# Two-layer graph residual-norm kernel: odd first-layer result blocks held in SBUF for the second layer, with block-sized scratch tensors merged

A Trainium2 kernel in raw Bass, reviewed for correctness before it was run.

## The reference

~~~python
import numpy as np
import jax
import jax.numpy as jnp
def _softmax(x, axis=-1):
    return jax.nn.softmax(x, axis=axis)
def _gelu(x):
    return jax.nn.gelu(x, approximate=True)
def _silu(x):
    return jax.nn.silu(x)
def _sigmoid(x):
    return jax.nn.sigmoid(x)
def _layernorm(x, axis=-1, eps=1e-05):
    m = jnp.mean(x, axis=axis, keepdims=True)
    v = jnp.var(x, axis=axis, keepdims=True)
    return (x - m) / jnp.sqrt(v + eps)
def _scatter_add(tgt, idx, src, axis=0):
    return tgt.at[idx].add(src)
def _segment_sum(src, seg, n):
    return jax.ops.segment_sum(src, seg, n)
kernel_name = 'mk_adj_resnorm_d2_adj_r2_ef6337'
def setup_inputs(seed: int=0):
    np.random.seed(seed)
    _w = jnp.asarray
    def _rec_inputs():
        import jax
        import jax.numpy as jnp
        _gk = jax.random.key(seed)
        x = -0.0005207 + 1.001 * jax.random.normal(jax.random.fold_in(_gk, 1), (8192, 128), jnp.float32)
        _a = jax.random.bernoulli(jax.random.fold_in(_gk, 2), 0.00195312, (8192, 8192))
        _a = jnp.logical_or(_a, jnp.swapaxes(_a, -1, -2))
        _a = jnp.logical_or(_a, jnp.eye(8192, dtype=bool))
        _af = _a.astype(jnp.float32)
        _af = _af * jax.random.uniform(jax.random.fold_in(_gk, 3), (8192, 8192), jnp.float32, 0.05, 1)
        adj = _af
        return (x, adj)
    x, adj = _rec_inputs()
    def _L0_gnn_setup():
        import jax, jax.numpy as jnp
        import numpy as np
        ALPHA = 0.1
        N, F = (8192, 128)
        key = jax.random.key(seed)
        k1, k2, k3 = jax.random.split(key, 3)
        x = jax.random.normal(k1, (N, F), dtype=jnp.float32)
        adj = jax.random.uniform(k2, (N, N), dtype=jnp.float32)
        h = jax.random.normal(k3, (N, F), dtype=jnp.float32)
        return {'x': x, 'adj': adj, 'h': h}
    _L0_gnn_all = _L0_gnn_setup()
    _L0_gnn_in = {k: v for k, v in _L0_gnn_all.items() if k in ('h',)}
    del _L0_gnn_all
    def _L1_gnn_setup():
        import jax, jax.numpy as jnp
        import numpy as np
        OVERFLOW_MARGIN = 1e-08
        N, D, OUT = (4096, 128, 128)
        key = jax.random.key(seed)
        k1, k2, k3 = jax.random.split(key, 3)
        values = jax.random.normal(k1, (N, D), dtype=jnp.float32)
        adjacency = jax.random.uniform(k2, (N, N), dtype=jnp.float32)
        W = jax.random.normal(k3, (D, OUT), dtype=jnp.float32) * 0.05
        b = jnp.zeros((OUT,), dtype=jnp.float32)
        return {'values': values, 'adjacency': adjacency, 'W': W, 'b': b}
    _L1_gnn_all = _L1_gnn_setup()
    _L1_gnn_in = {k: v for k, v in _L1_gnn_all.items() if k in ('W', 'b')}
    del _L1_gnn_all
    return {'x': x, 'adj': adj, 'L0_gnn_h': _L0_gnn_in['h'], 'L1_gnn_W': _L1_gnn_in['W'], 'L1_gnn_b': _L1_gnn_in['b']}
def reference(x, adj, L0_gnn_h, L1_gnn_W, L1_gnn_b):
    import jax
    import jax.numpy as jnp
    def _L0_gnn_ref(x, adj, h):
        import jax, jax.numpy as jnp
        import numpy as np
        ALPHA = 0.1
        N, F = (8192, 128)
        return (1.0 - ALPHA) * (adj @ x) + ALPHA * h
    def _L1_gnn_ref(values, adjacency, W, b):
        import jax, jax.numpy as jnp
        import numpy as np
        OVERFLOW_MARGIN = 1e-08
        N, D, OUT = (4096, 128, 128)
        fc_sc = values @ W + b
        d = jnp.sum(adjacency, axis=1)
        d_inv_sqrt = 1.0 / (jnp.sqrt(d) + OVERFLOW_MARGIN)
        laplacian = adjacency * d_inv_sqrt[:, None] * d_inv_sqrt[None, :]
        return laplacian @ fc_sc
    x = _layernorm(x + _L0_gnn_ref(x, adj, L0_gnn_h), axis=-1)
    x = _layernorm(x + _L1_gnn_ref(x, adj, L1_gnn_W, L1_gnn_b), axis=-1)
    return x
_drawn_inputs = setup_inputs
def setup_inputs(seed=0):
    import zlib
    import numpy as np
    out = dict(_drawn_inputs(seed))
    spreads = {'L1_gnn_b': (0.0, 0.1)}
    factors = {}
    for name, (base, spread) in spreads.items():
        noise = np.random.default_rng([zlib.crc32(name.encode()), seed]).standard_normal(out[name].shape)
        drawn = base * np.exp(spread * noise) if base else spread * noise
        out[name] = jnp.asarray(drawn.astype(out[name].dtype))
    for name, factor in factors.items():
        out[name] = (out[name] * factor).astype(out[name].dtype)
    return out
~~~

## The kernel before

This version passed the check below.

~~~python
from contextlib import ExitStack
import concourse.bass as bass
from concourse import mybir
F32 = mybir.dt.float32
F32R = mybir.dt.float32r
ACT = mybir.ActivationFunctionType
ALU = mybir.AluOpType
AX_X = mybir.AxisListType.X
P = 128
QUAD = 32
QUADS = P // QUAD
ROWS = 512
GROUPS = ROWS // QUAD
TILES = ROWS // P
CHUNK_SLICES = 8
RING = 4
BATCH = 4
SPLITS = BATCH - 1
TURNED = 4
PARTS = 2
LN_EPS = 1e-5
OVERFLOW_MARGIN = 1e-8
ALPHA = 0.1
def bass_adj_resnorm(nc, x, adj, h, w, b, out):
    N, F = x.shape
    assert F == P and N % (QUADS * QUAD * CHUNK_SLICES) == 0
    QCOLS = N // QUADS
    SLICES = QCOLS // QUAD
    CHUNKS = SLICES // CHUNK_SLICES
    CCOLS = CHUNK_SLICES * QUAD
    BATCHES = SLICES // BATCH
    PER_CHUNK = CHUNK_SLICES // BATCH
    BLOCKS = N // ROWS
    PAIRS = BLOCKS // 2
    PIECE = CHUNK_SLICES
    PIECES = CHUNKS
    assert CHUNKS % RING == 0 and BATCHES % TURNED == 0 and BLOCKS % 2 == 0 and PER_CHUNK == 2
    FULLS = SLICES // BATCH
    SLOT_USES = CHUNKS // RING
    LOAD = 16 * QUADS
    HELD = RING // 2
    TURN_ORDER = [*range(CHUNKS - RING, CHUNKS - HELD), *range(CHUNKS - RING), *range(CHUNKS - HELD, CHUNKS)]
    def chunk_at(p, turn):
        return TURN_ORDER[p] if turn else p
    def slot_at(p, turn):
        if not turn:
            return p % RING
        return p % HELD if p < CHUNKS - HELD else p % RING
    def batch_at(k, turn):
        return chunk_at(k // PER_CHUNK, turn) * PER_CHUNK + k % PER_CHUNK
    def rows_of(g, layer):
        if layer == 1:
            return g
        return BLOCKS - 1 if isinstance(g, int) and g == BLOCKS else g - BLOCKS - 1
    def by_vector(k):
        return k % 2 == 0
    adj_v = adj.rearrange("(k g r) c -> k r g c", g=GROUPS, r=QUAD)
    x_v = x.rearrange("(k p t) f -> k p t f", t=TILES, p=P)
    h_v = h.rearrange("(k p t) f -> k p t f", t=TILES, p=P)
    out_v = out.rearrange("(k p t) f -> k p t f", t=TILES, p=P)
    x1_d = nc.dram_tensor("x1_scratch", (N, F), F32).ap()
    y_d = nc.dram_tensor("y_scratch", (N, F), F32).ap()
    x1_v = x1_d.rearrange("(k p t) f -> k p t f", t=TILES, p=P)
    y_v = y_d.rearrange("(k p t) f -> k p t f", t=TILES, p=P)
    with ExitStack() as ctx:
        def sb(name, shape, dt=F32):
            return ctx.enter_context(nc.sbuf_tensor(name, shape, dt))
        def psum(name, shape):
            return ctx.enter_context(nc.psum_tensor(name, shape, F32))
        def sem(name):
            return ctx.enter_context(nc.semaphore(name))
        adj_in = sb("adj_in", [P, RING, GROUPS, CCOLS])
        turned = [sb(f"turned{t}", [P, SPLITS if by_vector(t) else BATCH, ROWS]) for t in range(TURNED)]
        high = sb("high", [P, PARTS, SPLITS, ROWS], F32R)
        low = sb("low", [P, PARTS, SPLITS, ROWS], F32R)
        op_full = sb("op_full", [P, FULLS, F])
        op_split = sb("op_split", [P, FULLS * SPLITS, 2, F], F32R)
        stage = sb("stage", [P, 2, PIECE, F])
        x_sum = sb("x_sum", [P, 2, PIECE])
        acc_sb = sb("acc_sb", [P, ROWS])
        resid = sb("resid", [P, TILES, F])
        h_nat = sb("h_nat", [P, TILES, F])
        xh = sb("xh", [P, TILES, F])
        pre = sb("pre", [P, TILES, F])
        normed = sb("normed", [P, TILES, F])
        x1T = sb("x1T", [P, ROWS])
        fc = sb("fc", [P, TILES, F])
        y = sb("y", [P, TILES, F])
        junk = sb("junk", [P, TILES, F])
        w_sb = sb("w_sb", [P, F])
        b_sb = sb("b_sb", [P, F])
        ident = sb("ident", [P, P])
        eps_sb = sb("eps_sb", [P, 1])
        last_col = sb("last_col", [P, TILES])
        deg_root = sb("deg_root", [P, TILES])
        dinv = sb("dinv", [P, TILES])
        dinv_all = sb("dinv_all", [P, BLOCKS * TILES])
        bn = sb("bn", [P, TILES, 6])
        fence = sb("fence", [P, 1])
        meanvar = sb("meanvar", [P, TILES, 2])
        std = sb("std", [P, TILES])
        rstd = sb("rstd", [P, TILES])
        shift = sb("shift", [P, TILES])
        acc = [psum(f"acc{i}", [P, ROWS]) for i in range(2)]
        turned_ps = [psum(f"turned_ps{i}", [P, ROWS]) for i in range(2)]
        nat = psum("nat", [P, TILES, F])
        x1T_ps = psum("x1T_ps", [P, ROWS])
        fc_ps = psum("fc_ps", [P, TILES, F])
        acc_rows = acc_sb[:, :].rearrange("f (p t) -> f t p", t=TILES)
        adj_loaded = [sem(f"adj_loaded{s}") for s in range(RING)]
        op_loaded = [sem(f"op_loaded{s}") for s in range(2)]
        const_loaded = sem("const_loaded")
        ident_zero = sem("ident_zero")
        ident_ready = sem("ident_ready")
        eps_ready = sem("eps_ready")
        x_summed = sem("x_summed")
        x_shift_ready = sem("x_shift_ready")
        x_shifted = sem("x_shifted")
        x_centred = sem("x_centred")
        op_high = sem("op_high")
        op_full_ready = sem("op_full_ready")
        x_low = sem("x_low")
        y_low = sem("y_low")
        turned_ready = sem("turned_ready")
        turned_ps_ready = sem("turned_ps_ready")
        high_ready = sem("high_ready")
        high_ps_ready = sem("high_ps_ready")
        low_ready = sem("low_ready")
        low_ps_ready = sem("low_ps_ready")
        highs_used = sem("highs_used")
        multiplied = sem("multiplied")
        acc_copied = sem("acc_copied")
        nat_ready = sem("nat_ready")
        resid_loaded = sem("resid_loaded")
        h_loaded = sem("h_loaded")
        last_col_ready = sem("last_col_ready")
        xh_ready = sem("xh_ready")
        dinv_cur = sem("dinv_cur")
        scaled = sem("scaled")
        pre_ready = sem("pre_ready")
        deg_shift = sem("deg_shift")
        dinv_ready = sem("dinv_ready")
        dinv_kept = sem("dinv_kept")
        bn_ready = sem("bn_ready")
        stats_ready = sem("stats_ready")
        std_ready = sem("std_ready")
        rstd_ready = sem("rstd_ready")
        shift_ready = sem("shift_ready")
        normed_ready = sem("normed_ready")
        normed_stored = sem("normed_stored")
        x1T_ready = sem("x1T_ready")
        x1T_copied = sem("x1T_copied")
        fc_done = sem("fc_done")
        fc_ready = sem("fc_ready")
        y_ready = sem("y_ready")
        y_stored = sem("y_stored")
        def walk(eng, pair):
            pair(0, 1, None)
            with eng.Fori(1, PAIRS - 1) as i:
                pair(i, 1, 1)
            pair(PAIRS - 1, 1, 1)
            pair(PAIRS, 2, 1)
            with eng.Fori(PAIRS + 1, 2 * PAIRS - 1) as i:
                pair(i, 2, 2)
            pair(2 * PAIRS - 1, 2, 2)
        def load_adj(eng, quads, rows, c, slot):
            for a in quads:
                cols = slice(a * QCOLS + c * CCOLS, a * QCOLS + (c + 1) * CCOLS)
                eng.dma_start(adj_in[a * QUAD:(a + 1) * QUAD, slot, :, :],
                              adj_v[rows, :, :, cols]).then_inc(adj_loaded[slot], 16)
        def load_stage(eng, source, p, q):
            for a in range(QUADS):
                rows = slice(a * QCOLS + q * PIECE * QUAD, a * QCOLS + (q + 1) * PIECE * QUAD)
                eng.dma_start(stage[a * QUAD:(a + 1) * QUAD, p % 2, :, :],
                              source[rows, :].rearrange("(s c) f -> c s f", c=QUAD)
                              ).then_inc(op_loaded[p % 2], 16)
        block = ctx.enter_context(nc.Block())
        @block.sync
        def _(sp):
            def load_op(source, p, q):
                sp.wait_ge(op_full_ready, p - 1)
                if p - 2 < PIECES:
                    sp.wait_ge(x_low, p - 1)
                else:
                    sp.wait_ge(y_low, p - 1 - PIECES)
                load_stage(sp, source, p, q)
            def load_y(p):
                q = chunk_at(p, True)
                sp.wait_ge(y_stored, 16 * (BLOCKS - BLOCKS // QUADS + (q * CCOLS) // ROWS + 1))
                load_op(y_d, PIECES + p, q)
            def load_chunk(g, rows, c):
                sp.wait_ge(turned_ready, g * BATCHES + PER_CHUNK * (c - RING + 1))
                load_adj(sp, (0, 1), rows, c, slot_at(c, False))
            def load_resid(g, rows, layer):
                if not (isinstance(g, int) and g == 0):
                    sp.wait_ge(pre_ready, g)
                if layer == 1:
                    sp.dma_start(resid[:, :, :], x_v[rows]).then_inc(resid_loaded, 16)
                    sp.dma_start(h_nat[:, :, :], h_v[rows]).then_inc(h_loaded, 16)
                else:
                    if isinstance(g, int) and g == BLOCKS:
                        sp.wait_ge(normed_stored, 16 * BLOCKS)
                    sp.dma_start(resid[:, :, :], x1_v[rows]).then_inc(resid_loaded, 16)
            def first_block():
                load_stage(sp, x, 0, 0)
                load_adj(sp, (0, 1), 0, 0, 0)
                sp.dma_start(w_sb[:, :], w).then_inc(const_loaded, 16)
                sp.dma_start(b_sb[:, :], b.rearrange("(a n) -> a n", a=1).to_broadcast((P, F))
                             ).then_inc(const_loaded, 16)
                load_adj(sp, (0, 1), 0, 1, 1)
                for c in range(2, RING):
                    load_op(x, c, c)
                    load_adj(sp, (0, 1), 0, c, c)
                for c in range(RING, CHUNKS):
                    load_op(x, c, c)
                    load_chunk(0, 0, c)
                    if c == CHUNKS - 2:
                        load_resid(0, 0, 1)
            def turn_block():
                for p in range(HELD):
                    load_y(p)
                for p in range(HELD, CHUNKS - HELD):
                    load_y(p)
                    sp.wait_ge(turned_ready, BLOCKS * BATCHES + PER_CHUNK * (p - HELD + 1))
                    load_adj(sp, (0, 1), rows_of(BLOCKS, 2), chunk_at(p, True), slot_at(p, True))
                load_chunk(BLOCKS + 1, rows_of(BLOCKS + 1, 2), 0)
                for p in range(CHUNKS - HELD, CHUNKS):
                    load_y(p)
                load_resid(BLOCKS, rows_of(BLOCKS, 2), 2)
            def pair(i, layer, before):
                for par in range(2):
                    g = 2 * i + par
                    rows = rows_of(g, layer)
                    peeled = before != layer and par == 0
                    if peeled:
                        first_block() if layer == 1 else turn_block()
                        continue
                    for c in range(CHUNKS):
                        if not (before != layer and layer == 2 and c == 0):
                            load_chunk(g, rows, c)
                        if c == CHUNKS - 2:
                            load_resid(g, rows, layer)
            walk(sp, pair)
            sp.wait_ge(normed_stored, 16 * 2 * BLOCKS)
        @block.vector
        def _(dve):
            def centre(q):
                s = q % 2
                dve.wait_ge(op_loaded[s], 16 * QUADS * (q // 2 + 1))
                nc.vector.tensor_reduce(x_sum[:, s, :], stage[:, s, :, :], AX_X, ALU.add).then_inc(x_summed, 1)
                dve.wait_ge(x_summed, q + 1)
                nc.vector.tensor_scalar(x_sum[:, s, :], x_sum[:, s, :], -1.0 / F, None,
                                        ALU.mult).then_inc(x_shift_ready, 1)
                dve.wait_ge(x_shift_ready, q + 1)
                nc.vector.tensor_tensor(stage[:, s, :, :], stage[:, s, :, :],
                                        x_sum[:, s, :].unsqueeze(2).to_broadcast((P, PIECE, F)),
                                        ALU.add).then_inc(x_shifted, 1)
                dve.wait_ge(x_shifted, q + 1)
                nc.vector.memset(stage[:, s, :, F - 1], 1.0).then_inc(x_centred, 1)
            def finish(k, g, layer):
                if k == 4 and layer == 1:
                    dve.wait_ge(resid_loaded, 16 * (g + 1))
                    dve.wait_ge(h_loaded, 16 * (g + 1))
                    nc.vector.scalar_tensor_tensor(xh[:, :, :], h_nat[:, :, :], ALPHA, resid[:, :, :],
                                                   ALU.mult, ALU.add).then_inc(xh_ready, 1)
                    dve.wait_ge(xh_ready, g + 1)
                    dve.wait_ge(last_col_ready, g + 1)
                    nc.vector.scalar_tensor_tensor(pre[:, :, 0:F - 1], nat[:, :, 0:F - 1], 1.0 - ALPHA,
                                                   xh[:, :, 0:F - 1], ALU.mult, ALU.add)
                    nc.vector.scalar_tensor_tensor(pre[:, :, F - 1], last_col[:, :], 1.0 - ALPHA,
                                                   xh[:, :, F - 1], ALU.mult, ALU.add).then_inc(pre_ready, 1)
                    nc.vector.tensor_scalar(deg_root[:, :], deg_root[:, :], OVERFLOW_MARGIN, None,
                                            ALU.add).then_inc(deg_shift, 1)
                    dve.wait_ge(deg_shift, g + 1)
                    nc.vector.reciprocal(dinv[:, :], deg_root[:, :]).then_inc(dinv_ready, 1)
                    dve.wait_ge(dinv_ready, g + 1)
                    nc.vector.tensor_copy(dinv_all[:, bass.ts(g, TILES)], dinv[:, :]).then_inc(dinv_kept, 1)
                if k == 4 and layer == 2:
                    dve.wait_ge(resid_loaded, 16 * (g + 1))
                    dve.wait_ge(scaled, g - BLOCKS + 1)
                    nc.vector.tensor_tensor(pre[:, :, :], xh[:, :, :], resid[:, :, :],
                                            ALU.add).then_inc(pre_ready, 1)
                if k == 5:
                    dve.wait_ge(pre_ready, g + 1)
                    for t in range(TILES):
                        last = nc.vector.bn_stats(bn[:, t, :], pre[:, t, :])
                    last.then_inc(bn_ready, 1)
                    dve.wait_ge(bn_ready, g + 1)
                    nc.vector.tensor_copy(fence[:, :], bn[:, 0, 0:1])
                    for t in range(TILES):
                        last = nc.vector.bn_aggr(meanvar[:, t, :], bn[:, t, :])
                    last.then_inc(stats_ready, 1)
                if k == 6:
                    dve.wait_ge(std_ready, g + 1)
                    nc.vector.reciprocal(rstd[:, :], std[:, :]).then_inc(rstd_ready, 1)
                    dve.wait_ge(rstd_ready, g + 1)
                    nc.vector.scalar_tensor_tensor(shift[:, :], meanvar[:, :, 0], -1.0, rstd[:, :],
                                                   ALU.mult, ALU.mult).then_inc(shift_ready, 1)
                if k == 9 and layer == 1:
                    dve.wait_ge(fc_done, g + 1)
                    nc.vector.tensor_tensor(fc[:, :, :], fc_ps[:, :, :],
                                            b_sb[:, :].unsqueeze(1).to_broadcast((P, TILES, F)),
                                            ALU.add).then_inc(fc_ready, 1)
            def y_low_part(p):
                q = chunk_at(p, True)
                dve.wait_ge(op_high, PIECES + p + 1)
                splits = slice(q * PER_CHUNK * SPLITS, (q + 1) * PER_CHUNK * SPLITS)
                lows = op_split[:, splits, 1, :].rearrange("p (k s) f -> p k s f", s=SPLITS)
                highs = op_split[:, splits, 0, :].bitcast(F32).rearrange("p (k s) f -> p k s f", s=SPLITS)
                raws = stage[:, p % 2, :, :].rearrange("p (k s) f -> p k s f", s=BATCH)[:, :, 1:BATCH, :]
                nc.vector.tensor_tensor(lows, raws, highs, ALU.subtract).then_inc(y_low, 1)
            def low_of_psum(n, k, even):
                dve.wait_ge(high_ps_ready, even + 1)
                if not (isinstance(n, int) and n < PARTS):
                    dve.wait_ge(multiplied, n - PARTS + 1)
                nc.vector.tensor_tensor(low[:, k % PARTS, SPLITS - 1, :], turned_ps[k // 2 % 2][:, :],
                                        high[:, k % PARTS, SPLITS - 1, :].bitcast(F32),
                                        ALU.subtract).then_inc(low_ps_ready, 1)
            def pair(i, layer, before):
                for par in range(2):
                    g = 2 * i + par
                    first = before is None and par == 0
                    turn = before is not None and before != layer and par == 0
                    for k in range(BATCHES):
                        n = g * BATCHES + k
                        even = g * (BATCHES // 2) + k // 2
                        c = k // PER_CHUNK
                        slot = slot_at(c, turn)
                        if k % PER_CHUNK == 0 and not turn:
                            use = g * SLOT_USES + c // RING + 1
                            if layer == 2 and slot >= HELD:
                                use = use - SLOT_USES
                            dve.wait_ge(adj_loaded[slot], use * LOAD)
                        if k % PER_CHUNK == 0 and turn and HELD <= c < CHUNKS - HELD:
                            dve.wait_ge(adj_loaded[slot], (g * SLOT_USES + c // HELD) * LOAD)
                        if not (first and k < TURNED):
                            dve.wait_ge(highs_used, n - TURNED + 1)
                            dve.wait_ge(low_ready, n - TURNED + 1)
                        s0 = k % PER_CHUNK * BATCH
                        m = BATCH - 1 if by_vector(k) else BATCH
                        view = adj_in[:, slot, :, :].rearrange("p g (s c) -> p s g c", c=QUAD)
                        nc.vector.transpose(
                            turned[k % TURNED][:, :, :].rearrange("p s (g r) -> p s g r", r=QUAD),
                            view[:, s0:s0 + m, :, :]).then_inc(turned_ready, 1)
                        if by_vector(k):
                            nc.vector.transpose(turned_ps[k // 2 % 2][:, :].rearrange("p (g r) -> p g r", r=QUAD),
                                                view[:, s0 + m, :, :]).then_inc(turned_ps_ready, 1)
                        else:
                            low_of_psum(n - 1, k - 1, even)
                        if turn and k % PER_CHUNK == 0:
                            y_low_part(k // PER_CHUNK)
                        if first and k % 2 == 1 and 2 + k // 2 < PIECES:
                            centre(2 + k // 2)
                        if par == 1:
                            finish(k, g - 1, layer)
                        elif before is not None:
                            finish(k, g - 1, before)
            nc.vector.memset(eps_sb[:, :], LN_EPS).then_inc(eps_ready, 1)
            centre(0)
            centre(1)
            walk(dve, pair)
            for k in range(BATCHES):
                finish(k, 2 * BLOCKS - 1, 2)
        @block.scalar
        def _(act):
            def prepare(piece):
                s, q = piece % 2, chunk_at(piece % PIECES, piece >= PIECES)
                if piece < PIECES:
                    act.wait_ge(x_centred, piece + 1)
                else:
                    act.wait_ge(op_loaded[s], 16 * QUADS * (piece // 2 + 1))
                    act.wait_ge(multiplied, (BLOCKS - 1) * BATCHES + PER_CHUNK * (q + 1))
                view = stage[:, s, :, :].rearrange("p (k s) f -> p k s f", s=BATCH)
                nc.scalar.copy(op_full[:, q * PER_CHUNK:(q + 1) * PER_CHUNK, :], view[:, :, 0, :]).then_inc(op_full_ready, 1)
                splits = slice(q * PER_CHUNK * SPLITS, (q + 1) * PER_CHUNK * SPLITS)
                nc.scalar.copy(op_split[:, splits, 0, :].rearrange("p (k s) f -> p k s f", s=SPLITS),
                               view[:, :, 1:BATCH, :]).then_inc(op_high, 1)
            def finish(k, g, layer, par):
                if k == 1:
                    act.wait_ge(multiplied, (g + 1) * BATCHES)
                    nc.scalar.copy(acc_sb[:, :], acc[par][:, :]).then_inc(acc_copied, 1)
                if k == 3:
                    act.wait_ge(nat_ready, g + 1)
                if k == 3 and layer == 1:
                    for t in range(TILES):
                        nc.scalar.activation(junk[:, t, 0:F - 1], nat[:, t, 0:F - 1], ACT.Copy, scale=-1.0,
                                             accum_out=last_col[:, t:t + 1])
                    nc.scalar.activation(deg_root[:, :], nat[:, :, F - 1], ACT.Sqrt).then_inc(last_col_ready, 1)
                if k == 3 and layer == 2:
                    act.wait_ge(dinv_kept, BLOCKS)
                    nc.scalar.copy(dinv[:, :], dinv_all[:, bass.ts(rows_of(g, 2), TILES)]).then_inc(dinv_cur, 1)
                    act.wait_ge(dinv_cur, g - BLOCKS + 1)
                    for t in range(TILES):
                        last = nc.scalar.activation(xh[:, t, :], nat[:, t, :], ACT.Copy, scale=dinv[:, t:t + 1])
                    last.then_inc(scaled, 1)
                if k == 5:
                    act.wait_ge(stats_ready, g + 1)
                    nc.scalar.activation(std[:, :], meanvar[:, :, 1], ACT.Sqrt,
                                         bias=eps_sb[:, 0:1]).then_inc(std_ready, 1)
                if k == 6:
                    act.wait_ge(shift_ready, g + 1)
                    if not (isinstance(g, int) and g == 0):
                        act.wait_ge(normed_stored, 16 * g)
                    for t in range(TILES):
                        last = nc.scalar.activation(normed[:, t, :], pre[:, t, :], ACT.Identity,
                                                    bias=shift[:, t:t + 1], scale=rstd[:, t:t + 1])
                    last.then_inc(normed_ready, 1)
                    act.wait_ge(normed_ready, g + 1)
                    rows = (x1_v if layer == 1 else out_v)[rows_of(g, layer)]
                    act.dma_start(rows, normed[:, :, :]).then_inc(normed_stored, 16)
                if k == 7 and layer == 1:
                    act.wait_ge(x1T_ready, g + 1)
                    nc.scalar.copy(x1T[:, :], x1T_ps[:, :]).then_inc(x1T_copied, 1)
                if k == 9 and layer == 1:
                    act.wait_ge(fc_ready, g + 1)
                    if not (isinstance(g, int) and g == 0):
                        act.wait_ge(y_stored, 16 * g)
                    for t in range(TILES):
                        last = nc.scalar.activation(y[:, t, :], fc[:, t, :], ACT.Copy, scale=dinv[:, t:t + 1])
                    last.then_inc(y_ready, 1)
                    act.wait_ge(y_ready, g + 1)
                    act.dma_start(y_v[g], y[:, :, :]).then_inc(y_stored, 16)
            def pair(i, layer, before):
                for par in range(2):
                    g = 2 * i + par
                    first = before is None and par == 0
                    turn = before is not None and before != layer and par == 0
                    for k in range(BATCHES):
                        n = g * BATCHES + k
                        even = g * (BATCHES // 2) + k // 2
                        parts = slice(0, SPLITS - 1 if by_vector(k) else SPLITS)
                        if turn and (k == 0 or k % PER_CHUNK == 1 and k // PER_CHUNK + 1 < PIECES):
                            prepare(PIECES + (k + 1) // PER_CHUNK)
                        if not (first and k < PARTS):
                            act.wait_ge(highs_used, n - PARTS + 1)
                            act.wait_ge(low_ready, n - PARTS + 1)
                            if by_vector(k):
                                act.wait_ge(low_ps_ready, even)
                        act.wait_ge(turned_ready, n + 1)
                        nc.scalar.copy(high[:, k % PARTS, parts, :],
                                       turned[k % TURNED][:, 1:, :]).then_inc(high_ready, 1)
                        if by_vector(k):
                            act.wait_ge(turned_ps_ready, even + 1)
                            nc.scalar.copy(high[:, k % PARTS, SPLITS - 1, :],
                                           turned_ps[k // 2 % 2][:, :]).then_inc(high_ps_ready, 1)
                        if first and k < RING - 2:
                            load_adj(act, (2, 3), 0, 2 + k, 2 + k)
                        if first and k % 2 == 1 and 2 + k // 2 < PIECES:
                            prepare(2 + k // 2)
                        if k % PER_CHUNK == PER_CHUNK - 1:
                            p = k // PER_CHUNK
                            before_turn = isinstance(g, int) and g == BLOCKS - 1
                            final = isinstance(g, int) and g == 2 * BLOCKS - 1
                            if turn and p + HELD < CHUNKS - HELD:
                                load_adj(act, (2, 3), rows_of(g, layer), chunk_at(p + HELD, True),
                                         slot_at(p, True))
                            elif not turn and p + RING < CHUNKS:
                                load_adj(act, (2, 3), rows_of(g, layer), p + RING, p % RING)
                            elif not (before_turn or final):
                                c = p + RING - CHUNKS
                                load_adj(act, (2, 3), rows_of(g + 1, layer), c, c)
                        if par == 1:
                            finish(k, g - 1, layer, 0)
                        elif before is not None:
                            finish(k, g - 1, before, 1)
            load_stage(act, x, 1, 1)
            load_adj(act, (2, 3), 0, 0, 0)
            load_adj(act, (2, 3), 0, 1, 1)
            act.wait_ge(eps_ready, 1)
            prepare(0)
            prepare(1)
            walk(act, pair)
            for k in range(BATCHES):
                finish(k, 2 * BLOCKS - 1, 2, 1)
        @block.gpsimd
        def _(pool):
            def prepare(q):
                s = q % 2
                pool.wait_ge(op_high, q + 1)
                splits = slice(q * PER_CHUNK * SPLITS, (q + 1) * PER_CHUNK * SPLITS)
                view = op_split[:, splits, :, :].rearrange("p (k s) h f -> p k s h f", s=SPLITS)
                for k in range(PER_CHUNK):
                    last = nc.gpsimd.tensor_tensor(view[:, k, :, 1, :],
                                                   stage[:, s, k * BATCH + 1:(k + 1) * BATCH, :],
                                                   view[:, k, :, 0, :].bitcast(F32), ALU.subtract)
                last.then_inc(x_low, 1)
            def pair(i, layer, before):
                for par in range(2):
                    g = 2 * i + par
                    first = before is None and par == 0
                    turn = before is not None and before != layer and par == 0
                    for k in range(BATCHES):
                        n = g * BATCHES + k
                        parts = slice(0, SPLITS - 1 if by_vector(k) else SPLITS)
                        pool.wait_ge(high_ready, n + 1)
                        if not (first and k < PARTS):
                            pool.wait_ge(multiplied, n - PARTS + 1)
                        nc.gpsimd.tensor_tensor(low[:, k % PARTS, parts, :], turned[k % TURNED][:, 1:, :],
                                                high[:, k % PARTS, parts, :].bitcast(F32),
                                                ALU.subtract).then_inc(low_ready, 1)
                        if first and k % 2 == 1 and 2 + k // 2 < PIECES:
                            prepare(2 + k // 2)
            nc.gpsimd.memset(ident[:, :], 0.0).then_inc(ident_zero, 1)
            pool.wait_ge(ident_zero, 1)
            nc.gpsimd.affine_select(out=ident[:, :], in_=ident[:, :], compare_op=ALU.not_equal, fill=1.0, base=0,
                                    pattern=[[-1, P]], channel_multiplier=1).then_inc(ident_ready, 1)
            prepare(0)
            prepare(1)
            walk(pool, pair)
        @block.tensor
        def _(pe):
            def finish(k, g, layer):
                if k == 1:
                    pe.wait_ge(acc_copied, g + 1)
                    for t in range(TILES):
                        last = nc.tensor.transpose(nat[:, t, :], acc_rows[:, t, :], ident[:, :])
                    last.then_inc(nat_ready, 1)
                if k == 6 and layer == 1:
                    pe.wait_ge(normed_ready, g + 1)
                    for t in range(TILES):
                        last = nc.tensor.transpose(x1T_ps[:, t * P:(t + 1) * P], normed[:, t, :], ident[:, :])
                    last.then_inc(x1T_ready, 1)
                if k == 7 and layer == 1:
                    pe.wait_ge(x1T_copied, g + 1)
                    for t in range(TILES):
                        last = nc.tensor.matmul(fc_ps[:, t, :], x1T[:, t * P:(t + 1) * P], w_sb[:, :],
                                                start=True, stop=True)
                    last.then_inc(fc_done, 1)
            def highs(n, k, kc, even, to):
                pe.wait_ge(turned_ready, n + 1)
                nc.tensor.matmul(to, op_full[:, kc, :], turned[k % TURNED][:, 0, :], start=k == 0, stop=False)
                pe.wait_ge(high_ready, n + 1)
                for s in range(SPLITS):
                    if s == SPLITS - 1 and by_vector(k):
                        pe.wait_ge(high_ps_ready, even + 1)
                    for part in (1, 0):
                        last = nc.tensor.matmul(to, op_split[:, kc * SPLITS + s, part, :], high[:, k % PARTS, s, :],
                                                start=False, stop=False)
                last.then_inc(highs_used, 1)
            def lows(n, k, kc, even, to):
                pe.wait_ge(low_ready, n + 1)
                for s in range(SPLITS):
                    if s == SPLITS - 1 and by_vector(k):
                        pe.wait_ge(low_ps_ready, even + 1)
                    last = nc.tensor.matmul(to, op_split[:, kc * SPLITS + s, 0, :], low[:, k % PARTS, s, :],
                                            start=False, stop=k == BATCHES - 1 and s == SPLITS - 1)
                last.then_inc(multiplied, 1)
            def pair(i, layer, before):
                for par in range(2):
                    g = 2 * i + par
                    first = before is None and par == 0
                    turn = before is not None and before != layer and par == 0
                    for k in range(BATCHES):
                        n = g * BATCHES + k
                        even = g * (BATCHES // 2) + k // 2
                        if first and k % PER_CHUNK == 0:
                            pe.wait_ge(op_full_ready, k // PER_CHUNK + 1)
                            pe.wait_ge(x_low, k // PER_CHUNK + 1)
                        if turn and k % PER_CHUNK == 0:
                            pe.wait_ge(op_full_ready, PIECES + k // PER_CHUNK + 1)
                            pe.wait_ge(y_low, k // PER_CHUNK + 1)
                        highs(n, k, batch_at(k, turn), even, acc[par][:, :])
                        if k > 0:
                            lows(n - 1, k - 1, batch_at(k - 1, turn), even, acc[par][:, :])
                        elif not first:
                            lows(n - 1, BATCHES - 1, BATCHES - 1, even - 1, acc[1 - par][:, :])
                        if par == 1:
                            finish(k, g - 1, layer)
                        elif before is not None:
                            finish(k, g - 1, before)
            pe.wait_ge(ident_ready, 1)
            pe.wait_ge(const_loaded, 32)
            walk(pe, pair)
            lows(2 * BLOCKS * BATCHES - 1, BATCHES - 1, BATCHES - 1, 0, acc[1][:, :])
            for k in range(BATCHES):
                finish(k, 2 * BLOCKS - 1, 2)
_INS = ['x', 'adj', 'L0_gnn_h', 'L1_gnn_W', 'L1_gnn_b']
def kernel(**inputs):
    import numpy as _np
    import concourse.bacc as _bacc
    from concourse import mybir as _mybir
    from concourse.bass_utils import run_bass_kernel_spmd as _run
    nc = _bacc.Bacc("TRN2", target_bir_lowering=False, num_devices=1)
    arrays, args = {}, []
    for name in _INS:
        a = _np.ascontiguousarray(inputs[name])
        arrays[f"in_{name}_dram"] = a
        args.append(nc.dram_tensor(f"in_{name}_dram", a.shape, _mybir.dt.from_np(a.dtype), kind="ExternalInput").ap())
    out = nc.dram_tensor("out_0_dram", inputs["x"].shape, _mybir.dt.float32, kind="ExternalOutput").ap()
    bass_adj_resnorm(nc, *args, out)
    r = _run(nc, [arrays], core_ids=[0])
    return r.results[0]["out_0_dram"]
~~~

## The change

The change keeps seven of the sixteen first-layer result blocks on chip in `x1_kept`, so that they are neither stored to `x1_scratch` nor reloaded as the second layer's residual. To make room it drops five block-sized buffers. `pre` now also holds h and the scaled aggregate, `y` also serves as the discard output and the biased product, and `acc_sb` also holds the transposed block. Waits and counts on `normed_stored` and `resid_loaded` are rewritten for the smaller number of transfers.

~~~diff
--- before.py
+++ after.py
@@ -47,8 +47,15 @@
             return p % RING
         return p % HELD if p < CHUNKS - HELD else p % RING
     def batch_at(k, turn):
         return chunk_at(k // PER_CHUNK, turn) * PER_CHUNK + k % PER_CHUNK
+    KEPT = PAIRS - 1
+    def kept_at(i, par, layer, before):
+        if par == 0 and layer == 1 and before == 1:
+            return i - 1
+        if par == 1 and layer == 2 and before == 2:
+            return i - PAIRS - 1
+        return None
     def rows_of(g, layer):
         if layer == 1:
             return g
         return BLOCKS - 1 if isinstance(g, int) and g == BLOCKS else g - BLOCKS - 1
@@ -78,16 +85,12 @@
         stage = sb("stage", [P, 2, PIECE, F])
         x_sum = sb("x_sum", [P, 2, PIECE])
         acc_sb = sb("acc_sb", [P, ROWS])
         resid = sb("resid", [P, TILES, F])
-        h_nat = sb("h_nat", [P, TILES, F])
-        xh = sb("xh", [P, TILES, F])
         pre = sb("pre", [P, TILES, F])
         normed = sb("normed", [P, TILES, F])
-        x1T = sb("x1T", [P, ROWS])
-        fc = sb("fc", [P, TILES, F])
         y = sb("y", [P, TILES, F])
-        junk = sb("junk", [P, TILES, F])
+        x1_kept = sb("x1_kept", [P, KEPT * TILES, F])
         w_sb = sb("w_sb", [P, F])
         b_sb = sb("b_sb", [P, F])
         ident = sb("ident", [P, P])
         eps_sb = sb("eps_sb", [P, 1])
@@ -147,8 +150,9 @@
         rstd_ready = sem("rstd_ready")
         shift_ready = sem("shift_ready")
         normed_ready = sem("normed_ready")
         normed_stored = sem("normed_stored")
+        x1_is_kept = sem("x1_is_kept")
         x1T_ready = sem("x1T_ready")
         x1T_copied = sem("x1T_copied")
         fc_done = sem("fc_done")
         fc_ready = sem("fc_ready")
@@ -195,12 +199,14 @@
                 if not (isinstance(g, int) and g == 0):
                     sp.wait_ge(pre_ready, g)
                 if layer == 1:
                     sp.dma_start(resid[:, :, :], x_v[rows]).then_inc(resid_loaded, 16)
-                    sp.dma_start(h_nat[:, :, :], h_v[rows]).then_inc(h_loaded, 16)
+                    if not (isinstance(g, int) and g == 0):
+                        sp.wait_ge(normed_ready, g)
+                    sp.dma_start(pre[:, :, :], h_v[rows]).then_inc(h_loaded, 16)
                 else:
                     if isinstance(g, int) and g == BLOCKS:
-                        sp.wait_ge(normed_stored, 16 * BLOCKS)
+                        sp.wait_ge(normed_stored, 16 * (BLOCKS - KEPT))
                     sp.dma_start(resid[:, :, :], x1_v[rows]).then_inc(resid_loaded, 16)
             def first_block():
                 load_stage(sp, x, 0, 0)
                 load_adj(sp, (0, 1), 0, 0, 0)
@@ -237,12 +243,12 @@
                         continue
                     for c in range(CHUNKS):
                         if not (before != layer and layer == 2 and c == 0):
                             load_chunk(g, rows, c)
-                        if c == CHUNKS - 2:
+                        if c == CHUNKS - 2 and (layer == 1 or par == 1):
                             load_resid(g, rows, layer)
             walk(sp, pair)
-            sp.wait_ge(normed_stored, 16 * 2 * BLOCKS)
+            sp.wait_ge(normed_stored, 16 * (2 * BLOCKS - KEPT))
         @block.vector
         def _(dve):
             def centre(q):
                 s = q % 2
@@ -256,31 +262,36 @@
                                         x_sum[:, s, :].unsqueeze(2).to_broadcast((P, PIECE, F)),
                                         ALU.add).then_inc(x_shifted, 1)
                 dve.wait_ge(x_shifted, q + 1)
                 nc.vector.memset(stage[:, s, :, F - 1], 1.0).then_inc(x_centred, 1)
-            def finish(k, g, layer):
+            def finish(k, g, layer, i, kept):
                 if k == 4 and layer == 1:
                     dve.wait_ge(resid_loaded, 16 * (g + 1))
                     dve.wait_ge(h_loaded, 16 * (g + 1))
-                    nc.vector.scalar_tensor_tensor(xh[:, :, :], h_nat[:, :, :], ALPHA, resid[:, :, :],
+                    nc.vector.scalar_tensor_tensor(pre[:, :, :], pre[:, :, :], ALPHA, resid[:, :, :],
                                                    ALU.mult, ALU.add).then_inc(xh_ready, 1)
                     dve.wait_ge(xh_ready, g + 1)
                     dve.wait_ge(last_col_ready, g + 1)
                     nc.vector.scalar_tensor_tensor(pre[:, :, 0:F - 1], nat[:, :, 0:F - 1], 1.0 - ALPHA,
-                                                   xh[:, :, 0:F - 1], ALU.mult, ALU.add)
+                                                   pre[:, :, 0:F - 1], ALU.mult, ALU.add)
                     nc.vector.scalar_tensor_tensor(pre[:, :, F - 1], last_col[:, :], 1.0 - ALPHA,
-                                                   xh[:, :, F - 1], ALU.mult, ALU.add).then_inc(pre_ready, 1)
+                                                   pre[:, :, F - 1], ALU.mult, ALU.add).then_inc(pre_ready, 1)
                     nc.vector.tensor_scalar(deg_root[:, :], deg_root[:, :], OVERFLOW_MARGIN, None,
                                             ALU.add).then_inc(deg_shift, 1)
                     dve.wait_ge(deg_shift, g + 1)
                     nc.vector.reciprocal(dinv[:, :], deg_root[:, :]).then_inc(dinv_ready, 1)
                     dve.wait_ge(dinv_ready, g + 1)
                     nc.vector.tensor_copy(dinv_all[:, bass.ts(g, TILES)], dinv[:, :]).then_inc(dinv_kept, 1)
                 if k == 4 and layer == 2:
-                    dve.wait_ge(resid_loaded, 16 * (g + 1))
                     dve.wait_ge(scaled, g - BLOCKS + 1)
-                    nc.vector.tensor_tensor(pre[:, :, :], xh[:, :, :], resid[:, :, :],
-                                            ALU.add).then_inc(pre_ready, 1)
+                    if kept is None:
+                        dve.wait_ge(resid_loaded, 16 * (BLOCKS + 1 + i - PAIRS))
+                        nc.vector.tensor_tensor(pre[:, :, :], pre[:, :, :], resid[:, :, :],
+                                                ALU.add).then_inc(pre_ready, 1)
+                    else:
+                        dve.wait_ge(x1_is_kept, KEPT)
+                        nc.vector.tensor_tensor(pre[:, :, :], pre[:, :, :], x1_kept[:, bass.ts(kept, TILES), :],
+                                                ALU.add).then_inc(pre_ready, 1)
                 if k == 5:
                     dve.wait_ge(pre_ready, g + 1)
                     for t in range(TILES):
                         last = nc.vector.bn_stats(bn[:, t, :], pre[:, t, :])
@@ -297,9 +308,9 @@
                     nc.vector.scalar_tensor_tensor(shift[:, :], meanvar[:, :, 0], -1.0, rstd[:, :],
                                                    ALU.mult, ALU.mult).then_inc(shift_ready, 1)
                 if k == 9 and layer == 1:
                     dve.wait_ge(fc_done, g + 1)
-                    nc.vector.tensor_tensor(fc[:, :, :], fc_ps[:, :, :],
+                    nc.vector.tensor_tensor(y[:, :, :], fc_ps[:, :, :],
                                             b_sb[:, :].unsqueeze(1).to_broadcast((P, TILES, F)),
                                             ALU.add).then_inc(fc_ready, 1)
             def y_low_part(p):
                 q = chunk_at(p, True)
@@ -351,17 +362,17 @@
                             y_low_part(k // PER_CHUNK)
                         if first and k % 2 == 1 and 2 + k // 2 < PIECES:
                             centre(2 + k // 2)
                         if par == 1:
-                            finish(k, g - 1, layer)
+                            finish(k, g - 1, layer, i, kept_at(i, par, layer, before))
                         elif before is not None:
-                            finish(k, g - 1, before)
+                            finish(k, g - 1, before, i, kept_at(i, par, layer, before))
             nc.vector.memset(eps_sb[:, :], LN_EPS).then_inc(eps_ready, 1)
             centre(0)
             centre(1)
             walk(dve, pair)
             for k in range(BATCHES):
-                finish(k, 2 * BLOCKS - 1, 2)
+                finish(k, 2 * BLOCKS - 1, 2, 2 * PAIRS, None)
         @block.scalar
         def _(act):
             def prepare(piece):
                 s, q = piece % 2, chunk_at(piece % PIECES, piece >= PIECES)
@@ -374,50 +385,55 @@
                 nc.scalar.copy(op_full[:, q * PER_CHUNK:(q + 1) * PER_CHUNK, :], view[:, :, 0, :]).then_inc(op_full_ready, 1)
                 splits = slice(q * PER_CHUNK * SPLITS, (q + 1) * PER_CHUNK * SPLITS)
                 nc.scalar.copy(op_split[:, splits, 0, :].rearrange("p (k s) f -> p k s f", s=SPLITS),
                                view[:, :, 1:BATCH, :]).then_inc(op_high, 1)
-            def finish(k, g, layer, par):
+            def finish(k, g, layer, par, i, kept):
                 if k == 1:
                     act.wait_ge(multiplied, (g + 1) * BATCHES)
                     nc.scalar.copy(acc_sb[:, :], acc[par][:, :]).then_inc(acc_copied, 1)
                 if k == 3:
                     act.wait_ge(nat_ready, g + 1)
                 if k == 3 and layer == 1:
-                    for t in range(TILES):
-                        nc.scalar.activation(junk[:, t, 0:F - 1], nat[:, t, 0:F - 1], ACT.Copy, scale=-1.0,
+                    if not (isinstance(g, int) and g == 0):
+                        act.wait_ge(y_stored, 16 * g)
+                    for t in range(TILES):
+                        nc.scalar.activation(y[:, t, 0:F - 1], nat[:, t, 0:F - 1], ACT.Copy, scale=-1.0,
                                              accum_out=last_col[:, t:t + 1])
                     nc.scalar.activation(deg_root[:, :], nat[:, :, F - 1], ACT.Sqrt).then_inc(last_col_ready, 1)
                 if k == 3 and layer == 2:
                     act.wait_ge(dinv_kept, BLOCKS)
                     nc.scalar.copy(dinv[:, :], dinv_all[:, bass.ts(rows_of(g, 2), TILES)]).then_inc(dinv_cur, 1)
                     act.wait_ge(dinv_cur, g - BLOCKS + 1)
                     for t in range(TILES):
-                        last = nc.scalar.activation(xh[:, t, :], nat[:, t, :], ACT.Copy, scale=dinv[:, t:t + 1])
+                        last = nc.scalar.activation(pre[:, t, :], nat[:, t, :], ACT.Copy, scale=dinv[:, t:t + 1])
                     last.then_inc(scaled, 1)
                 if k == 5:
                     act.wait_ge(stats_ready, g + 1)
                     nc.scalar.activation(std[:, :], meanvar[:, :, 1], ACT.Sqrt,
                                          bias=eps_sb[:, 0:1]).then_inc(std_ready, 1)
                 if k == 6:
                     act.wait_ge(shift_ready, g + 1)
-                    if not (isinstance(g, int) and g == 0):
-                        act.wait_ge(normed_stored, 16 * g)
+                    if layer == 2:
+                        act.wait_ge(normed_stored, 16 * (g - KEPT))
+                    elif not (isinstance(i, int) and i == 0):
+                        act.wait_ge(normed_stored, 16 * i)
                     for t in range(TILES):
                         last = nc.scalar.activation(normed[:, t, :], pre[:, t, :], ACT.Identity,
                                                     bias=shift[:, t:t + 1], scale=rstd[:, t:t + 1])
                     last.then_inc(normed_ready, 1)
                     act.wait_ge(normed_ready, g + 1)
-                    rows = (x1_v if layer == 1 else out_v)[rows_of(g, layer)]
-                    act.dma_start(rows, normed[:, :, :]).then_inc(normed_stored, 16)
+                    if layer == 1 and kept is not None:
+                        nc.scalar.copy(x1_kept[:, bass.ts(kept, TILES), :], normed[:, :, :]).then_inc(x1_is_kept, 1)
+                    else:
+                        rows = (x1_v if layer == 1 else out_v)[rows_of(g, layer)]
+                        act.dma_start(rows, normed[:, :, :]).then_inc(normed_stored, 16)
                 if k == 7 and layer == 1:
                     act.wait_ge(x1T_ready, g + 1)
-                    nc.scalar.copy(x1T[:, :], x1T_ps[:, :]).then_inc(x1T_copied, 1)
+                    nc.scalar.copy(acc_sb[:, :], x1T_ps[:, :]).then_inc(x1T_copied, 1)
                 if k == 9 and layer == 1:
                     act.wait_ge(fc_ready, g + 1)
-                    if not (isinstance(g, int) and g == 0):
-                        act.wait_ge(y_stored, 16 * g)
-                    for t in range(TILES):
-                        last = nc.scalar.activation(y[:, t, :], fc[:, t, :], ACT.Copy, scale=dinv[:, t:t + 1])
+                    for t in range(TILES):
+                        last = nc.scalar.activation(y[:, t, :], y[:, t, :], ACT.Copy, scale=dinv[:, t:t + 1])
                     last.then_inc(y_ready, 1)
                     act.wait_ge(y_ready, g + 1)
                     act.dma_start(y_v[g], y[:, :, :]).then_inc(y_stored, 16)
             def pair(i, layer, before):
@@ -459,20 +475,20 @@
                             elif not (before_turn or final):
                                 c = p + RING - CHUNKS
                                 load_adj(act, (2, 3), rows_of(g + 1, layer), c, c)
                         if par == 1:
-                            finish(k, g - 1, layer, 0)
+                            finish(k, g - 1, layer, 0, i, kept_at(i, par, layer, before))
                         elif before is not None:
-                            finish(k, g - 1, before, 1)
+                            finish(k, g - 1, before, 1, i, kept_at(i, par, layer, before))
             load_stage(act, x, 1, 1)
             load_adj(act, (2, 3), 0, 0, 0)
             load_adj(act, (2, 3), 0, 1, 1)
             act.wait_ge(eps_ready, 1)
             prepare(0)
             prepare(1)
             walk(act, pair)
             for k in range(BATCHES):
-                finish(k, 2 * BLOCKS - 1, 2, 1)
+                finish(k, 2 * BLOCKS - 1, 2, 1, 2 * PAIRS, None)
         @block.gpsimd
         def _(pool):
             def prepare(q):
                 s = q % 2
@@ -522,9 +538,9 @@
                     last.then_inc(x1T_ready, 1)
                 if k == 7 and layer == 1:
                     pe.wait_ge(x1T_copied, g + 1)
                     for t in range(TILES):
-                        last = nc.tensor.matmul(fc_ps[:, t, :], x1T[:, t * P:(t + 1) * P], w_sb[:, :],
+                        last = nc.tensor.matmul(fc_ps[:, t, :], acc_sb[:, t * P:(t + 1) * P], w_sb[:, :],
                                                 start=True, stop=True)
                     last.then_inc(fc_done, 1)
             def highs(n, k, kc, even, to):
                 pe.wait_ge(turned_ready, n + 1)
~~~

## The check

The check is the build for the chip, then a run in the instruction-level simulator with its race detector on. The run must end, and the outputs must be finite and agree with the reference within bounds. The ways it can end:

A. it passes
B. a data race: two accesses to the same memory (SBUF, PSUM or DRAM) that nothing orders, a PSUM bank conflict among them
C. a semaphore race: a wait that different increments can meet, or an increment or clear that is not ordered with a wait and can change what the wait sees
D. deadlock or hang: instructions wait on each other for ever, whether the build finds the cycle, the simulator stops, or the run times out
E. NaN or inf turns up in an output or on the way
F. wrong values: finite, but they differ from the reference by more than the check allows
G. a read of memory that was never written or still holds another tile's data, or an access out of bounds
H. the build refuses the kernel: no space, an operand or instruction that the hardware rules do not allow, or a check of the builder such as low-precision accumulation
I. the chip stops the program with an error

## The review, before the run

Constants: BLOCKS = 16, PAIRS = 8, BATCHES = 16, CHUNKS = 8, KEPT = 7.

**Index mapping.** In layer 1, `kept_at` returns `i - 1` when block 2i-1 is finished at par 0, for i = 1..7. Blocks 1, 3, ..., 13 therefore go to slots 0..6. Block 15 finishes in the turn pair (layer 2, before 1), gets None and is stored. In layer 2 it returns `i - PAIRS - 1` when g = 2i is finished, for i = 9..15. Slot j belongs to g = 2j+18, and `rows_of` gives 2j+1, the same block. Blocks 0, 2, ..., 14 and 15 are stored, and exactly those are reloaded. `x1_kept` has the layout of `normed`.

**`normed_stored`.** Layer 1 makes 9 stores. Before finishing 2i-1 or 2i, exactly i stores have been issued, which matches `16 * i`. Block 15 finishes at i = 8 after 8 stores. Layer 2 waits `16 * (g - KEPT)`: g = 16 gives 9 and g = 31 gives 24, both right. The final wait is for 25 = 9 + 16. The turn's `16 * (BLOCKS - KEPT)` is 9, so every x1 store lands before the first reload. One store is outstanding at a time.

**`resid_loaded`.** There are 16 loads in layer 1, one at the turn (17), then one at par 1 of each pair i, reaching 18 + (i - 8). The wait is 17 + (i - 8). Finish 16 at i = 8 needs 17, finish 17 at i = 9 needs 18, and the tail with i = 16 needs 25. All match. Each load still waits `pre_ready, g`, so no two are in flight together.

**`pre`.** The h DMA follows `sp.wait_ge(normed_ready, g)`. That covers the ACT reads of block g-1 and, through `stats_ready` and `shift_ready`, the DVE reads. DVE then waits `h_loaded`, and the in-place steps are separated by `xh_ready`. In layer 2, ACT writes `pre` after its own earlier `normed_ready` wait, and DVE follows through `scaled`.

**New stall on SP.** SP holds chunk 7 of block g until block g-1 is normalised at k = 6. Chunks 0..6 are already issued by then, and k = 6 needs only chunk 3. Chunk 7 is first needed at k = 14. No cycle.

**`y`.** The discard write at k = 3 waits `y_stored, 16 * g`, so the previous store has been read out. DVE's write at k = 9 follows through `last_col_ready` and `fc_done`. It fills every column, including F-1, which the discard skips. ACT scales in place after `fc_ready` and stores after `y_ready`.

**`acc_sb`.** The k = 7 write follows ACT's `nat_ready` wait at k = 3, so the natural-layout transposes have read it. The next k = 1 write comes after ACT's `fc_ready` wait, which implies `fc_done`. Shapes and dtype match the dropped `x1T`.

**`normed` with a kept block.** The kept copy has no DMA to wait for. The next overwrite is on the same engine, and later ACT increments return to ACT through `low_ready`. PE's reads are closed by `x1T_ready`. DVE waits `x1_is_kept` for 7, and there are exactly 7 increments.

**Space.** The large buffers are `adj_in` 65536, `turned` 28672, `high` and `low` 24576, `op_full` 8192, `op_split` 49152 and `stage` 8192. Five 2 KiB blocks add 10240, `x1_kept` 14336, constants 1536 and small tensors about 700. The total is about 211,140 bytes per partition. The Trainium skill's SBUF page gives about 208 KiB usable, or 212,992, so roughly 1.8 KiB is left. PSUM is unchanged and one semaphore is added.

**Numerics.** The operations and their order are the same as before. Only their destinations moved.

The place that deserves the least trust is the SBUF margin, followed by the run-time slice `x1_kept[:, bass.ts(kept, TILES), :]`. That slice is now an ACT output and a DVE second input. The same form on `dinv_all` already built, and the offsets stay within 0..6.

Chances: A 88%, B 4%, C 1%, D 1%, E 0.5%, F 1.5%, G 0.5%, H 3%, I 0.5%.

Forecast: A

## The result

The version passed the check.

## Why

The kernel moves seven first-layer blocks from DRAM into `x1_kept` and merges five scratch tensors into others. It holds because each write to a surviving buffer in its added role is ordered behind that buffer's last readers, and each transfer count was redone for 9 + 16 stores and 16 + 9 residual loads.

**The h block in `pre`.** `pre` used to be free of DMA. Now the h load of block g must follow every read of `pre` for block g-1. `sp.wait_ge(normed_ready, g)` covers the ACT normalisation directly. It covers the DVE statistics through `stats_ready`, `std_ready` and `shift_ready`. The older `sp.wait_ge(pre_ready, g)` alone would say only that `pre` had been written. The load could then overwrite it under `bn_stats` or the activation.

The new wait does not close a cycle. SP sits there with chunks 0..6 issued, and normalising block g-1 at k = 6 needs chunks of block g only up to 3.

**The discard output in `y`.** The first ACT write to `y` moved from k = 9 to k = 3, and `act.wait_ge(y_stored, 16 * g)` moved with it. Left at k = 9, the wait would have come only after the discard write. DVE's write at k = 9 follows through `x1T_copied` and `fc_done`. It fills column F-1, which the discard never writes.

**The transposed block in `acc_sb`.** ACT's write at k = 7 comes after its `nat_ready` wait, so PE has read the accumulator copy. The next write at k = 1 comes after ACT's `fc_ready` wait, which implies `fc_done`.

**`resid_loaded`.** Sixteen loads come from layer 1, one from the turn, then one per pair. The wait `16 * (BLOCKS + 1 + i - PAIRS)` asks for 17 at i = 8, 18 at i = 9, and 25 in the tail, as many as are issued. The old `16 * (g + 1)`, written in the reload branch, would have hung at g = 19. It wants 320, only 304 have been issued, and the next load waits on a later `pre_ready`.

**`normed_stored`.** Before block 2i-1 or 2i is normalised, i stores exist, hence `16 * i`. Layer 2 counts `16 * (g - KEPT)`, from 9 to 24 stores, and the end waits for 25. The old `16 * g` would have stopped ACT at g = 2, with one store issued and two wanted. Every store is awaited before the next is issued, so no two stores share the count.

**Kept slots.** Slot j is filled by block 2j+1 and read at g = 2j+18, whose row index is again 2j+1. A slot read for any other row index would add the wrong residual. DVE waits for `x1_is_kept` to reach 7, the number of copies made.

**Space.** By count the tensors take about 211,000 bytes per partition. The SBUF page of the Trainium skill gives roughly 208 KiB usable, about 212,992 bytes. One more 2 KiB block would reach the limit by that count.

The run passed as a whole. No run with a wait or count taken out is shown, so the failures described for the slips are traced from the code and not run. The exact space left and any gain in speed are not settled either.

## On a chip

The pass does not time the new SP wait on `normed_ready` or the extra ACT copies, and no chip run is shown. The Trainium skill's DMA page says DMAs on one queue are not ordered by that queue. The changed transfers do not rely on such order, because the code awaits a full completion count before each reuse of `pre`, `y`, `normed` or the stored x1 rows.

## The review in hindsight

The forecast was right. What decided it was recounting `normed_stored` and `resid_loaded` over both parities, the turn and the tail, and not only in the steady loop. The check of the SP stall was also needed. Adding a wait on a loading engine can close a cycle, and the review named the chunk that was held back (7), the last chunk needed (3), and the batch at which chunk 7 is first used (k = 14).

The buffer merges were closed one by one with a named wait, including column F-1 of `y`, which is easy to miss.

It placed least trust in the SBUF margin. Its sum was sound, with the small tensors slightly overstated at about 700 bytes (they add up to 552 before any padding), and the build accepted the layout.

## What to carry to other kernels

When scratch tensors are merged, find the first write to the surviving buffer in its new role and check that the wait for its last reader, a DMA included, stands before that write. Check the next write in the old role against the new role's readers in the same way. When some transfers are removed from a loop, recount every wait on their semaphores over peeled trips, parities and the tail, because a count tied to the block number can then ask for transfers that never come. When a loading engine gains a wait, list which loads it has already issued and which ones the awaited work still needs.
